# A change to a kernel

A Trainium2 kernel in raw Bass. Each change is traced through the code before it is run; then its result is given, and at the end why.

## The inputs

From the reference program:

~~~python
kernel_name = 'mk_vit_tower_d1_tok_img768_r4_7cfedf'
~~~

The reference program's inputs, by name, type and shape:

~~~text
x: float32 [64, 12, 224, 224]
L0_tok_channel_weights: float32 [12, 192]
L0_attn_w_qkv: float32 [192, 576]
L0_attn_w_proj: float32 [192, 192]
L0_attn_b_proj: float32 [192]
L0_ffn_router_w: float32 [8, 192]
L0_ffn_w1: float32 [8, 192, 768]
L0_ffn_b1: float32 [8, 768]
L0_ffn_w2: float32 [8, 768, 192]
L0_ffn_b2: float32 [8, 192]
~~~

## The kernel

This version passes the check below. Parts that the changes do not touch are left out, as marked.

~~~python
from contextlib import ExitStack
import numpy as np
import concourse.bass as bass
from concourse import mybir
ALU = mybir.AluOpType
ACT = mybir.ActivationFunctionType
F32 = mybir.dt.float32
BF16 = mybir.dt.bfloat16
I32 = mybir.dt.int32
U32 = mybir.dt.uint32
AX = mybir.AxisListType
B, C, IMG, PATCH = 64, 12, 224, 16
G = IMG // PATCH
NTOK = G * G
E = 192
HEADS, HD = 12, 16
NE, FF = 8, 768
EPS = 1e-5
IPS = 4
STEPS = B // IPS
TOK = NTOK // 2
NT = 2 * IPS
EIGHTH = PATCH * PATCH // 8
GROUPS = IPS * C // 16
NSUM = GROUPS * NTOK
U = C + 1
NF = U * (U + 1) // 2
FOFF = [sum(U - a for a in range(i)) for i in range(U)]
HV = HD + 1
NV = HEADS * HV
ATT = E + U
KA = (ATT + 1) // 2
KB = ATT - KA
RES = E + NE
ROW = E + NE + 1
T = 512
TP = T // 128
MC = FF // 128
KH = E // 2
KC = E - 128 + 1
FB = 5
TOKENS = B * NTOK
CAP = TOKENS + T
IDLE = NE * CAP
CHUNKS = 14
XSLOTS = 7
HALVES = 2
SUMS = NSUM // (CHUNKS * HALVES)
TILES_PER_STEP = 3
PRO = 4
WIDE = 2
MIDDLE = (STEPS - PRO + WIDE) * TILES_PER_STEP
TU = TP // 2
TAIL = 7
TILES = MIDDLE + TAIL * TILES_PER_STEP
# ... lines 56 to 60 left out
_C = {}
_W = 0
# ... lines 63 to 68 left out
CONSTS = _W
def constants():
    c = np.zeros((128, CONSTS), np.float32)
    def put(name, a, rows):
        o, w = _C[name]
        c[:rows, o:o + w] = np.asarray(a, np.float32).reshape(rows, w)
    put("ident", np.eye(128), 128)
    w = IPS * C
    put("mixinit", np.eye(w, 2 * w), w)
    put("spread", np.tile(np.eye(C), (1, IPS)), C)
    put("block", np.kron(np.eye(IPS), np.ones((C, C))), w)
    first = np.zeros((U, NF))
    second = np.zeros((U, NF))
    once = np.ones(NF)
    for i in range(U):
        for k in range(i, U):
            f = FOFF[i] + k - i
            first[i, f] = second[k, f] = 1
            if i == k:
                once[f] = 0.5
    put("self", np.concatenate([first * once, second], 1), U)
    put("selg", np.concatenate([first * once, second, second * once, first], 1), U)
    e00 = np.zeros((U, U))
    e00[0, 0] = 1
    put("e00", e00, U)
    wv = np.zeros((U, HEADS, HV))
    wv[0, :, HD] = 1
    put("wvinit", wv, U)
    put("iota", np.tile(np.arange(NE), (128, 1)), 128)
    put("base", np.tile(np.arange(NE) * CAP, (128, 1)), 128)
    t = np.arange(NT)
    put("ids", (t % IPS) * NTOK + (t // IPS) * TOK + np.arange(TOK)[:, None], TOK)
    put("tri", np.arange(TOK)[:, None] < np.where(np.arange(128) < TOK, np.arange(128), 0), TOK)
    pad = np.arange(TOKENS, TOKENS + T, dtype=np.int32).reshape(128, TP)
    return c, pad
STEP_ALONE = """S1 S2 P P S3 P P P P P P P P P P P S4 S5 P P P P S6.0 S6.1 S6.2 S6.3 S7.0 P P S7.1 S8.0 S8.1 S8.2 P S8.3 P
    S10 R V.0 V.1 V.2 P V.3 P P S11 P S9 Q0 Q1 P P Q2 P Q3""".split()
ORDER = [
    """S1 P P L J M2 S2 P N0 N1 N2 X0 M3 N3 P P X1 P S3 S4 P I M4 M5 P P Y N4 S5 N5""".split(),
    """M0 M1 M2 X0 S6.0 P S6.1 N0 N1 S6.2 P M3 X1 N2 P N3 P S6.3 S7.0 <A S7.1 P P S8.0 L M4 M5 J S8.1 P P P P""".split(),
    """M0 S8.2 S8.3 S10 R <A P <N4 <N5 <Y M1 M2 <I V.0 S11 N0 P X0 M3 V.1 S9 N1 V.2 N2 Q0 P V.3 X1 M4 Q1 Q2 P
       Q3 L P I P M5""".split(),
    """M0 <A <Y <N3 <N4 <N5 <J P P P M1""".split(),
]
LAST = """P S1 S2 S3 P P P P P P P P P S4 S5 P P P G0 S6.0 S6.1 S6.2 S6.3 S7.0 P S7.1 P G4 P P S8.0 S8.1 S8.2 S8.3 S10
    R V.0 V.1 V.2 P V.3 P P P S11 P G2 S9 Q0 P Q1 Q2 Q3 P G3 P P P P""".split()
TAIL_ORDER = [
    """N0 M2 X0 M3 X1 L J N1 M4 M5""".split(),
    """M0 M1 <N2 <Y M2 <N3 <N4 <N5 <I N0 N1 X0 M3 L X1 N2 J M4 I M5 <A N3 N4 N5""".split(),
    """M0 <Y <A M1 M2 X0 N0 M3 X1 N1 M4 M5 N2 L J A N3 N4 I N5 Y""".split(),
    """M0 M1""".split(),
]
PARTS = CHUNKS * HALVES
assert STEP_ALONE.count("P") == sum(o.count("P") for o in ORDER) == LAST.count("P") == PARTS
def vit_layer(nc, x, cw, w_qkv, w_proj, b_proj, router, w1, w2, b2, consts, padids, out):
    rows_d = nc.dram_tensor("rows_d", [IDLE + T, ROW], F32, kind="Internal").ap()
    b2_d = nc.dram_tensor("b2_d", [NE, 3, E], BF16, kind="Internal").ap()
    with ExitStack() as ctx:
        def sb(name, shape, dt=F32):
            return ctx.enter_context(nc.sbuf_tensor(name, shape, dt))
        def sem(name):
            return ctx.enter_context(nc.semaphore(name))
        ps = ctx.enter_context(nc.psum_tensor("ps", [128, 8, 512], F32))
# ... lines 132 to 140 left out
        b2s = sb("b2s", [NE, 3, E], BF16)
        pad = sb("pad", [128, TP, ROW])
        padi = sb("padi", [128, TP], I32)
        xbuf = sb("xbuf", [128, XSLOTS, HALVES, SUMS, EIGHTH])
# ... lines 145 to 177 left out
        sloti = sb("sloti", [TOK, 2 * NT], I32)
        rows = sb("rows", [TOK, NT, ROW])
        endi = sb("endi", [1, NE], I32)
        cons = sb("cons", [128, NE])
        pend = sb("pend", [128, NE])
        pmax = sb("pmax", [128, NE])
        pidx = sb("pidx", [128, NE], U32)
        pick = sb("pick", [128, 8])
        hotE = sb("hotE", [128, 3, NE])
        tmpE = sb("tmpE", [128, NE])
        seli = sb("seli", [1, 3, 2], I32)
        avail = sb("avail", [128, NE])
        xr = sb("xr", [128, 3, TP, ROW])
        w1a = sb("w1a", [128, 3, FF])
        w1b = sb("w1b", [KC, 3, FF])
        w2a = sb("w2a", [128, NE, MC, E])
        b2t = sb("b2t", [128, NE, E], BF16)
        xa = sb("xa", [128, 3, T])
        xb = sb("xb", [KC, 3, T])
        hid = sb("hid", [128, 3, T])
        ridx = sb("ridx", [128, 3, TP], I32)
        gmul = sb("gmul", [128, TP, NE])
        gate = sb("gate", [128, 3, TP])
        ys = sb("ys", [128, 3, TP, E])
        def part_of(t):
            flat = t.rearrange("p a b -> p (a b)") if len(t.shape) == 3 else t.rearrange("p a b c -> p (a b c)")
            used = [0]
            def view(rows, *dims):
                n = int(np.prod(dims))
                used[0] += n
                v = flat[0:rows, used[0] - n:used[0]]
                names = " ".join("abc"[:len(dims)])
                return v.rearrange(f"p ({names}) -> p {names}", **{k: d for k, d in zip("abc", dims)})
            return view
        in_hid, in_xr = part_of(hid[:]), part_of(xr[:])
        repeat = in_hid(IPS * C, IPS * C * 8)
        resT = in_hid(KH, 4, KA)
        qk = in_hid(HD, 2, HEADS, U)
        atmp = in_hid(NF, 2, NF)
        amat = in_hid(U, HEADS, U)
        afac = in_xr(NF, 2, 2 * NF).rearrange("p a (b f) -> p a b f", b=2)
        cws, cwc, rts = in_xr(C, E), in_xr(C, E), in_xr(NE, E)
        b2f = in_xr(NE, 2, E)
        gram, cwT, rtT = in_xr(C, C + IPS * C), in_xr(KH, 2, U), in_xr(KH, 2, NE)
        pos = prod[:].rearrange("p t c -> p (t c)")[:, 0:NT * NE]
        bmat = ys[0:U].rearrange("p a n e -> p (a n e)")[:, 0:HEADS * 2 * NF].rearrange("p (h f) -> p h f", h=HEADS)
        wqkv = w1a[0:KH].rearrange("p b f -> p (b f)")[:, 0:2 * 3 * E].rearrange("p (a f) -> p a f", a=2)
        def const(name, rows=128):
            o, w = _C[name]
            return cst[0:rows, o:o + w]
        d_cst, d_cw, d_w, d_b2, d_pad = sem("d_cst"), sem("d_cw"), sem("d_w"), sem("d_b2"), sem("d_pad")
        d_x = [sem(f"d_x{i}") for i in range(XSLOTS)]
        d_h1, d_scat, d_add = sem("d_h1"), sem("d_scat"), sem("d_add")
        d_rows = [sem(f"d_rows{i}") for i in range(3)]
        d_w1 = [sem(f"d_w1_{i}") for i in range(3)]
        d_w2 = sem("d_w2")
        SETUP = {
            "pool": ["zeros", "fills", "pad"],
            "dve": ["copies", "cwc", "router", "cwT", "rtT", "gram", "wide", "mix", "mixg", "b2", "amat"]
# ... lines 237 to 242 left out
        def given(engine, name, ins):
            ins.then_inc(s_set[engine], 1)
        def set_wait(eng, engine, name):
            eng.wait_ge(s_set[engine], SETUP[engine].index(name) + 1)
# ... lines 247 to 262 left out
        s_slots = sem("slots_ready")
        s_pick = sem("tile_picked")
        s_free = sem("adds_landed")
        s_idx = sem("row_numbers_kept")
        s_xt, s_xa, s_xd = sem("rows_turned"), sem("xT_by_act"), sem("xT_by_dve")
        s_h, s_hT = sem("hidden_ready"), sem("hidden_gelu")
        s_n, s_y, s_ys = sem("chunk_added"), sem("y_ready"), sem("y_scaled")
        s_gate = sem("gate_ready")
        s_avail = sem("lists_counted")
        s_waits = sem("waits_passed")
        s_ends = sem("list_ends_ready")
        NUMB, TURN, RESB = (1, 2, 0, 1), (2, 0, 1, 2), (0, 1, 2, 0)
        USES = ("M0", "M1", "M2", "X0", "M3", "X1", "M4", "M5")
        def bank(b, name):
            return 3 + (len(USES) * b + USES.index(name)) % 3
        in_tail = [False]
        at_end = [False]
        def groups(j):
            if isinstance(j, int):
                return TP if j < MIDDLE else TU
            return TU if in_tail[0] else TP
        def ybank(g, b, n):
            return 6 + n // 2 if g == TP else (0, 6, 7)[b % 3]
        def yout(g, b, n):
            return ps[:, ybank(g, b, n), (n % 2) * E:(n % 2 + 1) * E]
        def adds_before(j):
            if groups(j) == TP:
                return j * (16 * TP) + 16 * TP
            return (j - MIDDLE) * (16 * TU) + 16 * TP * (MIDDLE + 1)
        def factors(h):
            return ps[0:NF, 3 + h % FB, 0:4 * NF].rearrange("p (a b f) -> p b a f", a=2, b=2)
        now = [0, -1]
        def loads_to(ahead, each):
            return (now[0] + (now[1] + ahead) // TILES_PER_STEP) * each + each
        wv3 = const("wvinit", U).rearrange("p (h v) -> p h v", h=HEADS)
        outv = out[0:TOKENS].rearrange("(b h p) e -> b p h e", h=2, p=TOK)
        def tiles_do(eng, handlers, s=None, i=None, with_tiles=True, with_step=True, pooling=True, last=False):
            part = 0
            lists = [LAST if last else STEP_ALONE]
            if with_tiles:
                lists = TAIL_ORDER if at_end[0] else ORDER
            for b, names in enumerate(lists):
                for name in names:
                    before = name[0] == "<"
                    if name[before] in "LJMXNYAI":
                        if with_tiles and name[before] in handlers:
                            now[:] = [i, b - before]
                            handlers[name[before]](i * TILES_PER_STEP + b - before, (b - before) % 3,
                                                   *([int(name[before + 1:])] if name[before + 1:] else []))
                    elif name[0] == "P":
                        if with_step and pooling and "P" in handlers:
                            handlers["P"](s, part)
                        part += 1
                    elif with_step:
                        stage, quarter = (name.split(".") + [""])[0:2] if name[0] != "Q" else ("Q", name[1:])
                        if stage in handlers:
                            handlers[stage](s, *([int(quarter)] if quarter else []))
        def schedule(eng, handlers, before_tail=None):
            tiles_do(eng, handlers, s=0, with_tiles=False)
            with eng.Fori(1, PRO - 1) as s:
# ... lines 323 to 337 left out
        def after_first(s):
            return not isinstance(s, int) or s > 0
        def later(stage):
            return lambda s, *a: stage(s, *a) if after_first(s) else None
        def wait_first(eng, signal, value):
            eng.wait_ge(signal, value)
            eng.sem_inc(s_waits, 1)
        block = ctx.enter_context(nc.Block())
        @block.sync
        def _(sp):
            sp.dma_start(cst[:], consts).then_inc(d_cst, 16)
            def load_chunk(s, k):
                sp.dma_start(xbuf[:, k % XSLOTS].rearrange("p h n w -> p (h n w)"),
                             x[bass.ds(s * (CHUNKS * 128) + k * 128, 128)]).then_inc(d_x[k % XSLOTS], 16)
            weights = [
                (wqkv, w_qkv.rearrange("(h p) f -> p h f", p=KH)),
# ... lines 354 to 379 left out
            def P(s, p):
                k = p // HALVES + XSLOTS
                if p % HALVES == HALVES - 1 and (k < CHUNKS or steps_left[0]):
                    sp.wait_ge(s_pooled, s * PARTS + PARTS + p + 1)
                    load_chunk(s + 1 + k // CHUNKS, k % CHUNKS)
            def load_rows(j, buf, listed, first=False):
                wait_first(sp, s_pick, j + 1)
                row = sp.value_load(seli[0:1, buf, 1:2], min_val=0, max_val=IDLE)
                if not first:
                    wait_first(sp, s_xt, j * 2 - 2)
                    wait_first(sp, s_idx, j - 1)
                wait_first(sp, d_scat, listed * (32 * NT))
                sp.wait_ge(d_h1, listed * 32)
                g = groups(j)
                sp.dma_start(xr[:, buf, 0:g], rows_d[bass.ds(row, 128 * g)]
                             .rearrange("(p n) c -> p n c", n=g)).then_inc(d_rows[buf], 16)
            def load_w1(j, buf, first=False):
                e = sp.value_load(seli[0:1, buf, 0:1], min_val=0, max_val=NE - 1)
                if not first:
                    wait_first(sp, s_hT, j * MC - 2 * MC + 2)
                sp.dma_start(w1a[:, buf], w1[bass.ds(e, 1), 0:128]
                             .rearrange("b p f -> p (b f)")).then_inc(d_w1[buf], 16)
                sp.dma_start(w1b[:, buf], w1[bass.ds(e, 1), 128:128 + KC]
                             .rearrange("b p f -> p (b f)")).then_inc(d_w1[buf], 16)
            listed = [None]
            steps_left = [True]
            def L(j, b):
                load_rows(j + 2, (b + 2) % 3, listed[0])
            def J(j, b):
                load_w1(j + 2, (b + 2) % 3)
            def S10(s):
                if isinstance(s, int) and s < PRO - 1:
                    for e in range(s * NE // (PRO - 1), (s + 1) * NE // (PRO - 1)):
                        sp.dma_start(w2a[:, e].rearrange("p m f -> p (m f)"), w2[e]).then_inc(d_w2, 16)
                sp.wait_ge(s_h1, s * IPS + IPS)
                for hf in range(2):
                    sp.dma_start(outv[bass.ds(s * IPS, IPS), :, hf].rearrange("b p e -> p b e"),
                                 h1s[:, hf * IPS:(hf + 1) * IPS, 0:E]).then_inc(d_h1, 16)
            def G4(s):
                for j in range(2):
                    load_rows(j, j, PRO - 1, first=True)
                    load_w1(j, j, first=True)
# ... lines 422 to 432 left out
            for e in range(NE):
                end = sp.value_load(endi[0:1, e:e + 1], min_val=e * CAP,
                                    max_val=e * CAP + TOKENS)
                sp.dma_start(rows_d[bass.ds(end, T)].rearrange("(p n) c -> p n c", n=TP), pad[:]).then_inc(d_pad, 16)
            sp.wait_ge(d_pad, 32 + 16 * NE)
            listed[0] = STEPS
            at_end[0] = True
            for i in range(WIDE):
                tiles_do(sp, handlers, i=i + MIDDLE // TILES_PER_STEP - WIDE, with_step=False)
            in_tail[0] = True
            with sp.Fori(0, TAIL) as i:
                tiles_do(sp, handlers, i=i + MIDDLE // TILES_PER_STEP, with_step=False)
            in_tail[0] = at_end[0] = False
            sp.wait_ge(d_add, adds_before(TILES))
            for buf in range(3):
                loads = (TILES + 4 - buf) // 3
                sp.wait_ge(d_rows[buf], 16 * loads)
                sp.wait_ge(d_w1[buf], 32 * loads)
        @block.gpsimd
        def _(pool):
            pool.sem_inc(s_free, 2)
            given("pool", "zeros", nc.gpsimd.memset(pad[:], 0.0))
            nc.gpsimd.memset(phi[:, :, 0:1], 1.0)
            nc.gpsimd.memset(att[:, :, ATT - 1:ATT], 1.0)
            nc.gpsimd.memset(mask[:], 0.0)
            nc.gpsimd.memset(ones[:], 1.0)
            nc.gpsimd.memset(cwT[:, :, 0:1], 0.0)
            nc.gpsimd.memset(b2t[:], 0.0)
            given("pool", "fills", nc.gpsimd.memset(rstd1[:], 1.0))
            pool.wait_ge(d_w, 16 * 7)
            set_wait(pool, "pool", "zeros")
            given("pool", "pad", nc.gpsimd.tensor_copy(pad[:, :, ROW - 1:ROW].bitcast(I32), padi[:].unsqueeze(2)))
            def Q(s, q):
                if q == 0:
                    wait_first(pool, s_norm, s * 4 + 4)
                    wait_first(pool, s_slots, s + 1)
                for t in (2 * q, 2 * q + 1):
                    for k in range(2):
                        pool.indirect_dma_start(
                            rows_d, bass.IndirectOffsetOnAxis(ap=sloti[:, k * NT + t:k * NT + t + 1], axis=0),
                            rows[:, t, :], None).then_inc(d_scat, 16)
            def A(j, b):
                g = groups(j)
                pool.wait_ge(d_add, adds_before(j))
                pool.sem_inc(s_free, 1)
                pool.wait_ge(s_idx, j + 1)
                wait_first(pool, s_ys, j * TP + 2 * TP)
                for n in range(g):
                    pool.indirect_dma_start(
                        out, bass.IndirectOffsetOnAxis(ap=ridx[:, b, n:n + 1], axis=0),
                        ys[:, b, n, :], None, compute_op=ALU.add).then_inc(d_add, 16)
            def G0(s):
                wait_first(pool, d_pad, 32)
                for n in range(TP):
                    pool.indirect_dma_start(
                        out, bass.IndirectOffsetOnAxis(ap=padi[:, n:n + 1], axis=0),
                        pad[:, n, 0:E], None, compute_op=ALU.add).then_inc(d_add, 16)
            schedule(pool, {"Q": Q, "A": A, "G0": G0})
        @block.scalar
        def _(act):
# ... lines 493 to 506 left out
            def S3(s):
                act.wait_ge(s_g, s + 1)
                copy(gts[:].rearrange("p i f -> p (i f)"), ps[0:U, 0, 0:IPS * NF]).then_inc(s_gts, 1)
                act.wait_ge(s_phT, s + 1)
                copy(phiT[:].rearrange("p (a b) -> p a b", a=2), ps[0:NF, 1:3, 0:IPS * TOK]).then_inc(s_phTs, 1)
            def S4(s):
                act.wait_ge(s_gw, s + 1)
                copy(gws[:].rearrange("p (a b) v -> p a (b v)", a=2), ps[0:NF, 0:2, 0:2 * NV]).then_inc(s_gws, 1)
            def S5(s):
                act.wait_ge(s_u, s + 1)
                hh = HEADS // 2
                w = hh * IPS * HV
                copy(us[:, 0:hh].rearrange("p h i v -> p (h i v)"), ps[0:NF, 2, 0:w])
                copy(us[:, hh:HEADS].rearrange("p h i v -> p (h i v)"), ps[0:NF, 0, 0:w]).then_inc(s_us, 1)
            def S7(s, g):
                act.wait_ge(s_turn, s * 4 + 2 * g + 1)
                copy(attA[:, g * IPS * TOK:(g + 1) * IPS * TOK],
                     ps[0:KA, TURN[2 * g], 0:IPS * TOK]).then_inc(s_tA, 1)
            def S8(s, q):
                if q == 0:
                    if after_first(s):
                        act.wait_ge(d_h1, s * 32)
                act.wait_ge(s_res, s * 4 + q + 1)
                copy(h1s[:, 2 * q:2 * q + 2, :],
                     ps[0:TOK, RESB[q], 0:2 * RES].rearrange("p (a r) -> p a r", a=2)).then_inc(s_h1, 1)
            def V(s, q):
                if q == 0:
                    act.wait_ge(s_gap, s + 1)
                    nc.scalar.activation(th[:], gap[:], ACT.Tanh, scale=0.5).then_inc(s_th, 1)
                    if after_first(s):
                        act.wait_ge(d_scat, s * (32 * NT))
                for t in (2 * q, 2 * q + 1):
                    last = nc.scalar.activation(rows[:, t, 0:E], h1s[:, t, 0:E], ACT.Identity,
                                                bias=shift2[:, t:t + 1], scale=rstd2[:, t:t + 1])
                last.then_inc(s_norm, 1)
            def M(j, b, m):
                act.wait_ge(s_h, j * MC + m + 1)
                act.wait_ge(s_n, j * MC + m + 1)
                g = groups(j)
                nc.scalar.activation(hid[:, m % 3, 0:128 * g], ps[:, bank(b, f"M{m}"), 0:128 * g],
                                     ACT.Gelu).then_inc(s_hT, 1)
            def X(j, b, q):
                if q == 1:
                    return
                nb = (b + 1) % 3
                g = groups(j + 1)
                act.wait_ge(s_xt, j * 2 + 3)
                copy(xa[:, nb, 0:128 * g], ps[:, bank(b, "X0"), 0:128 * g]).then_inc(s_xa, 1)
            def Y(j, b):
                act.wait_ge(s_gate, j + 1)
                act.wait_ge(s_free, j + 1)
                g = groups(j)
                for i in range(g):
                    if i == 0 and g == TP:
                        act.wait_ge(s_y, j + 1)
                    elif i == g - 2:
                        act.wait_ge(s_n, j * MC + MC + 3)
                    nc.scalar.activation(ys[:, b, i, :], yout(g, b, i), ACT.Copy,
                                         scale=gate[:, b, i:i + 1]).then_inc(s_ys, TP // g)
            def G2(s):
                now[:] = [0, -1]
                X(-1, -1, 0)
            def G3(s):
                now[:] = [0, 0]
                M(0, 0, 0)
                M(0, 0, 1)
            set_wait(act, "pe", "bmat")
            given("act", "bmat", copy(bmat.rearrange("p (a b) f -> p a (b f)", b=2), ps[0:U, 0:6, 0:4 * NF]))
            for h in range(HEADS):
                set_wait(act, "pe", f"factors{h}")
                if h >= 2:
                    set_wait(act, "dve", f"score{h - 2}")
                given("act", f"factors{h}", copy(afac[:, h % 2], factors(h)[:, 1]))
                if h == 1:
                    S3(0)
                elif h == 7:
                    S4(0)
            schedule(act, {"S3": later(S3), "S4": later(S4), "S5": S5, "S7": S7, "S8": S8, "V": V, "M": M,
                           "X": X, "Y": Y, "G2": G2, "G3": G3})
        @block.tensor
        def _(pe):
            mm = nc.tensor.matmul
            ident = const("ident")
            pe.sem_inc(s_n, 3)
            def turn(dst, src):
                n = src.shape[0]
                return nc.tensor.transpose(dst, src, ident[0:n, 0:n])
            set_wait(pe, "dve", "router")
            for hf in range(2):
                cols = slice(hf * KH, (hf + 1) * KH)
                turn(ps[0:KH, 0, hf * C:(hf + 1) * C], cwc[:, cols])
                last = turn(ps[0:KH, 0, 64 + hf * NE:64 + (hf + 1) * NE], rts[:, cols])
            given("pe", "turned", last)
            set_wait(pe, "pool", "fills")
            set_wait(pe, "dve", "cwT")
            for hf in range(2):
                last = mm(ps[0:C, 2, 0:C], cwT[:, hf, 1:U], cwT[:, hf, 1:U], start=hf == 0, stop=hf == 1)
            given("pe", "gram", last)
            set_wait(pe, "dve", "gram")
# ... lines 606 to 642 left out
            def S1(s):
                pe.wait_ge(s_pooled, s * PARTS + PARTS)
                for hf in range(2):
                    for g in range(GROUPS):
                        o = g * NTOK + hf * TOK
                        last = mm(ps[0:TOK, 1, hf * 96:(hf + 1) * 96], red[:, o:o + TOK], mixg[:, g],
                                  start=g == 0, stop=g == GROUPS - 1)
                last.then_inc(s_mix, 1)
            def S3(s):
                pe.wait_ge(s_phi, s + 1)
                for i in range(IPS):
                    for hf in range(2):
                        t = hf * IPS + i
                        last = mm(ps[0:U, 0, i * NF:(i + 1) * NF], phi[:, t, 0:U], phi[:, t, :],
                                  start=hf == 0, stop=hf == 1)
                last.then_inc(s_g, 1)
                for t in range(NT):
                    last = turn(ps[0:NF, 1 + t // IPS, (t % IPS) * TOK:(t % IPS + 1) * TOK], phi[:, t, :])
                last.then_inc(s_phT, 1)
            def S4(s):
                pe.wait_ge(s_gts, s + 1)
                pe.wait_ge(s_phTs, s + 1)
                for i in range(IPS):
                    last = mm(ps[0:NF, i // 2, (i % 2) * NV:(i % 2 + 1) * NV], gts[:, i, :],
                              const("wvinit", U), start=True, stop=True)
                last.then_inc(s_gw, 1)
            def S5(s):
                pe.wait_ge(s_gws, s + 1)
                for h in range(HEADS):
                    w = IPS * HV
                    bank, o = (2, h) if h < HEADS // 2 else (0, h - HEADS // 2)
                    last = mm(ps[0:NF, bank, o * w:(o + 1) * w].rearrange("p (i v) -> p i v", i=IPS),
                              score[:, h, :], gws[:, :, h * HV:(h + 1) * HV], start=True, stop=True)
                last.then_inc(s_u, 1)
            def S6(s, q):
                if q == 0:
                    pe.wait_ge(s_us, s + 1)
                elif q == 3:
                    pe.wait_ge(s_att, s * 4 + 1)
                for t in (2 * q, 2 * q + 1):
                    last = mm(ps[0:TOK, NUMB[q], (t % 2) * NV:(t % 2 + 1) * NV],
                              phiT[:, t * TOK:(t + 1) * TOK], us[:, :, t % IPS, :], start=True, stop=True)
                    if t % 2:
                        last.then_inc(s_num, 1)
            def S7(s, g):
                for c in range(2):
                    k, w, o = 2 * g + c, (KA, KB)[c], (0, KA)[c]
                    pe.wait_ge(s_att, s * 4 + (2, 3, 4, 4)[k])
                    if k == 3:
                        pe.wait_ge(s_tA, s * 2 + 1)
                    for i in range(IPS):
                        last = turn(ps[0:w, TURN[k], i * TOK:(i + 1) * TOK], att[:, g * IPS + i, o:o + w])
                    last.then_inc(s_turn, 1)
            def S8(s, q):
                pe.wait_ge(s_tA, s * 2 + (1, 2, 2, 2)[q])
                pe.wait_ge(s_tB, s * 2 + (1, 1, 2, 2)[q])
                if q == 3:
                    pe.wait_ge(s_h1, s * 4 + 1)
                for t in (2 * q, 2 * q + 1):
                    o = ps[0:TOK, RESB[q], (t % 2) * RES:(t % 2 + 1) * RES]
                    mm(o, attA[:, t * TOK:(t + 1) * TOK], resA[:], start=True, stop=False)
                    last = mm(o, attB[:, t * TOK:(t + 1) * TOK], resB[:], start=False, stop=True)
                last.then_inc(s_res, 1)
            def S9(s):
                pe.wait_ge(s_mask, s + 1)
                w = (NT + 1) * NE
                mm(ps[:, 2, 0:w], tri[:], mask[:], start=True, stop=False)
                for k in range(1, NT + 1):
                    last = mm(ps[:, 2, k * NE:w], ones[0:TOK], mask[:, 0:w - k * NE], start=False, stop=k == NT)
                last.then_inc(s_rank, 1)
            def M(j, b, m):
                if m == 0:
                    pe.wait_ge(d_w1[b % 3], loads_to(0, 32))
                    pe.wait_ge(s_xa, j + 1)
                    pe.wait_ge(s_xd, j + 1)
                elif m == 4:
                    pe.wait_ge(s_xa, j + 2)
                else:
                    pe.wait_ge(s_hT, j * MC + {1: 1, 2: 2, 3: 4, 5: 6}[m])
                g = groups(j)
                cols = slice(m * 128, (m + 1) * 128)
                o = ps[:, bank(b, f"M{m}"), 0:128 * g]
                mm(o, w1a[:, b, cols], xa[:, b, 0:128 * g], start=True, stop=False)
                mm(o, w1b[:, b, cols], xb[:, b, 0:128 * g], start=False, stop=True).then_inc(s_h, 1)
            def X(j, b, q, first=False):
                nb = (b + 1) % 3
                if q == 0:
                    pe.wait_ge(d_rows[nb], loads_to(1, 16))
                if not first:
                    pe.wait_ge(s_hT, j * MC + (3, 5)[q])
                lo, hi = ((0, 128), (128, ROW - 1))[q]
                for n in range(groups(j + 1)):
                    last = turn(ps[0:hi - lo, bank(b, f"X{q}"), n * 128:(n + 1) * 128], xr[:, nb, n, lo:hi])
                last.then_inc(s_xt, 1)
            expert = {}
            def N(j, b, m):
                if m == 0:
                    expert[b % 3] = pe.value_load(seli[0:1, b % 3, 0:1], min_val=0, max_val=NE - 1)
                w = w2a[:, bass.ds(expert[b % 3], 1), m, :].rearrange("p a f -> p (a f)")
                pe.wait_ge(s_hT, j * MC + m + 3)
                g = groups(j)
                for n in range(g):
                    cols = slice(n * 128, (n + 1) * 128)
                    if m == 0 and n % 2 == 0:
                        pe.wait_ge(s_ys, j * TP + (n + 2 if g == TP else 0))
                        mm(ps[:, ybank(g, b, n), 0:2 * E].rearrange("p (a e) -> p a e", a=2), ones[:],
                           b2t[:, bass.ds(expert[b % 3], 1), :].to_broadcast([128, 2, E]), start=True, stop=False)
                    last = mm(yout(g, b, n), hid[:, m % 3, cols], w, start=False,
                              stop=m == MC - 1 and n % 2 == 1)
                    if m == MC - 1 and n == 1 and g == TP:
                        last.then_inc(s_y, 1)
                last.then_inc(s_n, 1)
            def G2(s):
                now[:] = [0, -1]
                X(-1, -1, 0, first=True)
                X(-1, -1, 1, first=True)
            def G3(s):
                pe.wait_ge(d_w2, 16 * NE)
                pe.wait_ge(d_b2, 32)
                now[:] = [0, 0]
                M(0, 0, 0)
                M(0, 0, 1)
            set_wait(pe, "dve", "amat")
            for h in range(HEADS):
                last = mm(ps[0:U, h // 2, (h % 2) * 2 * NF:(h % 2 + 1) * 2 * NF], amat[:, h, :],
                          const("self", U), start=True, stop=True)
            given("pe", "bmat", last)
# ... lines 770 to 788 left out
        def _(dve):
            V = nc.vector
# ... lines 791 to 793 left out
            def mark(ins, kind="step"):
                pos_[kind] += 1
                return ins.then_inc(own_sem[kind], 1)
            def own(i, kind="step", alone=False):
                wait = wait_first if alone else type(dve).wait_ge
                wait(dve, own_sem[kind], i * links[kind] + pos_[kind])
            def bc(ap, n):
                return ap.unsqueeze(len(ap.shape)).to_broadcast(list(ap.shape) + [n])
            def P(s, p, first=False):
                k, h = p // HALVES, p % HALVES
                if p == 0 and not first:
                    dve.wait_ge(s_mix, s + 1)
                if h == 0:
                    dve.wait_ge(d_x[k % XSLOTS], (s + 1) * (16 * CHUNKS // XSLOTS) + 16 * (k // XSLOTS) + 16)
                V.tensor_reduce(red[:, p * SUMS:(p + 1) * SUMS], xbuf[:, k % XSLOTS, h], AX.X,
                                ALU.add).then_inc(s_pooled, 1)
            n_set = [0]
            n_early = [0]
            def link(ins):
                n_set[0] += 1
                ins.then_inc(s_dvs, 1)
                dve.wait_ge(s_dvs, n_set[0])
            pooled = iter(range(PARTS))
            def pool_first(n):
                for _ in range(n):
                    P(-1, next(pooled), first=True)
            dve.wait_ge(d_cst, 16)
            V.tensor_copy(repeat.rearrange("p (k u) -> p k u", u=8),
                          const("ident", IPS * C)[:, 0:IPS * C].unsqueeze(2).to_broadcast([IPS * C, IPS * C, 8]))
            V.memset(xb[KC - 1:KC], 1.0)
            V.tensor_copy(base[:], const("base"))
            V.tensor_copy(cons[:], const("base"))
            V.tensor_copy(ids[:], const("ids", TOK))
            given("dve", "copies", V.tensor_copy(tri[:], const("tri", TOK)))
            dve.wait_ge(d_cw, 32)
            link(V.tensor_reduce(small[:, 0:1], cws[:], AX.X, ALU.add))
            link(V.tensor_scalar(small[:, 1:2], small[:, 0:1], -1.0 / E, None, ALU.mult))
            given("dve", "cwc", V.tensor_scalar(cwc[:], cws[:], small[:, 1:2], None, ALU.add))
            link(V.tensor_reduce(smallr[:, 0:1], rts[:], AX.X, ALU.add))
            link(V.tensor_scalar(smallr[:, 1:2], smallr[:, 0:1], -1.0 / E, None, ALU.mult))
            given("dve", "router", V.tensor_scalar(rts[:], rts[:], smallr[:, 1:2], None, ALU.add))
            pool_first(1)
            set_wait(dve, "pe", "turned")
            given("dve", "cwT", V.tensor_copy(cwT[:, :, 1:U], ps[0:KH, 0, 0:2 * C].rearrange("p (a c) -> p a c", a=2)))
            given("dve", "rtT", V.tensor_copy(rtT[:], ps[0:KH, 0, 64:64 + 2 * NE].rearrange("p (a c) -> p a c", a=2)))
            pool_first(1)
            set_wait(dve, "pe", "gram")
            given("dve", "gram", V.tensor_scalar(gram[:, 0:C], ps[0:C, 2, 0:C], 1.0 / E, None, ALU.mult))
            set_wait(dve, "pe", "wide")
            given("dve", "wide", V.tensor_copy(gram[:, C:C + IPS * C], ps[0:C, 2, 64:64 + IPS * C]))
# ... lines 844 to 857 left out
            def inverse_root(s, y, v):
                mark(V.tensor_scalar(y.bitcast(I32), v.bitcast(I32), -0.5, float(0x5f3759df), ALU.mult, ALU.add))
                own(s)
                for _ in range(3):
                    mark(V.tensor_tensor(newton[:, 0], y, y, ALU.mult))
                    own(s)
                    mark(V.scalar_tensor_tensor(out=newton[:, 1], in0=newton[:, 0], scalar=-0.5, in1=v,
                                                op0=ALU.mult, op1=ALU.mult))
                    own(s)
                    mark(V.scalar_tensor_tensor(out=y, in0=newton[:, 1], scalar=1.5, in1=y,
                                                op0=ALU.add, op1=ALU.mult))
                    own(s)
# ... lines 870 to 890 left out
            def S6(s, q):
                dve.wait_ge(s_num, s * 4 + q + 1)
                num = ps[0:TOK, NUMB[q], 0:2 * NV].rearrange("p (a h v) -> p a h v", a=2, h=HEADS)
                if q:
                    dve.wait_ge(s_att, s * 4 + q)
                mark(V.reciprocal(rden[:].unsqueeze(3), num[:, :, :, HD:HV]))
                own(s)
                V.tensor_tensor(att[:, 2 * q:2 * q + 2, 0:E].rearrange("p a (h d) -> p a h d", h=HEADS),
                                num[:, :, :, 0:HD], bc(rden[:], HD), ALU.mult).then_inc(s_att, 1)
            def S7(s, g):
                dve.wait_ge(s_turn, s * 4 + 2 * g + 2)
                V.tensor_copy(attB[:, g * IPS * TOK:(g + 1) * IPS * TOK],
                              ps[0:KB, TURN[2 * g + 1], 0:IPS * TOK]).then_inc(s_tB, 1)
            def S8(s, q):
                dve.wait_ge(s_h1, s * 4 + q + 1)
                for t in (2 * q, 2 * q + 1):
                    V.bn_stats(stats[:, t, :], h1s[:, t, 0:E])
                    last = V.max(top[:, t, :], h1s[:, t, E:RES])
                mark(last)
# ... lines 910 to 925 left out
            def R(s):
                inverse_root(s, rstd2[:], var2[:])
                V.scalar_tensor_tensor(out=shift2[:].unsqueeze(2), in0=mv[:, :, 0:1], scalar=-1.0,
                                       in1=rstd2[:].unsqueeze(2), op0=ALU.mult, op1=ALU.mult)
                V.tensor_tensor(gap[:], gap[:], rstd2[:], ALU.mult).then_inc(s_gap, 1)
# ... lines 931 to 960 left out
            def count_rows(n):
                V.tensor_copy(avail[:], base[:]).then_inc(s_avail, 1)
                wait_first(dve, s_avail, n)
            primed = []
            def S1(s):
                pos_["step"] = 0
                if primed:
                    count_rows(s - PRO + 2)
            def L(j, b):
                nb = (b + 2) % 3
                pos_["pick"] = 0
                def then(ins, alone=False):
                    mark(ins, "pick")
                    own(j + 2, "pick", alone)
# ... lines 975 to 977 left out
                V.tensor_copy(pick[:, 0:1], pidx[:, 0:1])
                then(V.tensor_scalar(pick[:, 1:2], pmax[:, 0:1], 0.0, None, ALU.is_le))
                then(V.tensor_scalar(hotE[:, nb], const("iota"), pick[:, 0:1], None, ALU.is_equal))
                then(V.tensor_tensor(tmpE[:], hotE[:, nb], cons[:], ALU.mult))
                V.tensor_reduce(pick[:, 2:3], tmpE[:], AX.X, ALU.add)
                then(V.scalar_tensor_tensor(out=cons[:], in0=hotE[:, nb], scalar=float(128 * groups(j + 2)), in1=cons[:],
                                            op0=ALU.mult, op1=ALU.add))
                then(V.tensor_scalar(pick[:, 3:4], pick[:, 2:3], -1.0, float(IDLE), ALU.mult, ALU.add))
                then(V.scalar_tensor_tensor(out=pick[:, 4:5], in0=pick[:, 3:4], scalar=pick[:, 1:2],
                                            in1=pick[:, 2:3], op0=ALU.mult, op1=ALU.add))
                V.tensor_copy(seli[0:1, nb, 0:1], pick[0:1, 0:1])
                V.tensor_copy(seli[0:1, nb, 1:2], pick[0:1, 4:5]).then_inc(s_pick, 1)
                assert pos_["pick"] == links["pick"], pos_
            def X(j, b, q, first=False):
                nb = (b + 1) % 3
                g = groups(j + 1)
                if q == 0:
                    dve.wait_ge(d_rows[nb], loads_to(1, 16))
                    if not first:
                        dve.wait_ge(s_gate, j + 1)
                    mark(V.tensor_tensor(gmul[:, 0:g], xr[:, nb, 0:g, E:E + NE],
                                         hotE[:, nb].unsqueeze(1).to_broadcast([128, g, NE]), ALU.mult), "gate")
                    pos_["gate"] = 1
                    own(j + 1, "gate")
                    V.tensor_reduce(gate[:, nb, 0:g], gmul[:, 0:g], AX.X, ALU.add).then_inc(s_gate, 1)
                else:
                    dve.wait_ge(s_xt, j * 2 + 4)
                    V.tensor_copy(xb[0:KC - 1, nb, 0:128 * g],
                                  ps[0:KC - 1, bank(b, "X1"), 0:128 * g]).then_inc(s_xd, 1)
            def I(j, b):
                nb = (b + 1) % 3
                dve.wait_ge(s_free, j + 2)
                g = groups(j + 1)
                V.tensor_copy(ridx[:, nb, 0:g].unsqueeze(2),
                              xr[:, nb, 0:g, ROW - 1:ROW].bitcast(I32)).then_inc(s_idx, 1)
            def G0(s):
                count_rows(1)
                L(-2, -2)
                L(-1, -1)
            def G2(s):
                now[:] = [0, -1]
                primed.append(True)
                X(-1, -1, 0, first=True)
                X(-1, -1, 1)
                I(-1, -1)
            def list_ends():
                V.tensor_copy(endi[:], base[0:1, :]).then_inc(s_ends, 1)
                count_rows(STEPS - PRO + 2)
# ... lines 1026 to 1033 left out
            for h in range(HEADS):
                if h in (2, 4, 6, 8, 10):
                    for _ in range(3 if h == 2 else 1):
                        P(0, n_early[0])
                        n_early[0] += 1
# ... lines 1039 to 1043 left out
            set_wait(dve, "dve", f"score{HEADS - 1}")
            given("dve", "score", V.tensor_scalar(score[0:1, :, 0:1], score[0:1, :, 0:1], 0.5, None, ALU.add))
            def P_left(s, p):
                if after_first(s) or p >= n_early[0]:
                    P(s, p)
            schedule(dve, {"P": P_left, "S1": later(S1), "S2": later(S2), "S6": S6, "S7": S7, "S8": S8, "S10": S10, "R": R,
                           "S11": S11, "S9": S9, "L": L, "X": X, "I": I, "G0": G0, "G2": G2},
                     before_tail=list_ends)
    return nc
_INS = ["x", "L0_tok_channel_weights", "L0_attn_w_qkv", "L0_attn_w_proj", "L0_attn_b_proj", "L0_ffn_router_w",
        "L0_ffn_w1", "L0_ffn_w2", "L0_ffn_b2"]
def kernel(**inputs):
    import concourse.bacc as bacc
    from concourse.bass_utils import run_bass_kernel_spmd as run
    nc = bacc.Bacc("TRN2", target_bir_lowering=False, num_devices=1)
    arrays, args = {}, []
    def give(name, a):
        arrays[name] = np.ascontiguousarray(a)
        args.append(nc.dram_tensor(name, arrays[name].shape, mybir.dt.from_np(arrays[name].dtype),
                                   kind="ExternalInput").ap())
    for name in _INS:
        a = np.asarray(inputs[name])
        if name == "L0_ffn_w1":
            a = np.concatenate([a, np.asarray(inputs["L0_ffn_b1"])[:, None]], 1)
        elif name == "L0_ffn_w2":
            a = a.reshape(NE, MC, 128, E).transpose(0, 2, 1, 3).reshape(NE, 128, MC * E)
        elif name == "x":
            a = a.reshape(STEPS, GROUPS, 16, G, 8, 2, G, PATCH).transpose(0, 2, 4, 1, 3, 6, 5, 7)
            a = a.reshape(STEPS, 128, CHUNKS, HALVES * SUMS * EIGHTH).transpose(0, 2, 1, 3)
            a = a.reshape(STEPS * CHUNKS * 128, HALVES * SUMS * EIGHTH)
        give(name, a)
    for name, a in zip(("consts", "padids"), constants()):
        give(name, a)
    args.append(nc.dram_tensor("result", (TOKENS + T, E), F32, kind="ExternalOutput").ap())
    vit_layer(nc, *args)
    got = run(nc, [arrays], core_ids=[0]).results[0]["result"]
    return got[:TOKENS].reshape(B, NTOK, E)
~~~

## The check

Each version is built for the chip and then run in the instruction-level simulator with its race detector on. The run must end, and the outputs must be finite and agree with the reference within bounds. A version can fail by a data race, a semaphore race, a deadlock, NaN or inf, wrong values, a read of memory that it has not written, or a refusal by the build. The simulator fills memory that was never written with NaN and refuses most reads of bytes that still belong to an earlier tile.

## Change 1, to the kernel above

~~~diff
--- before.py
+++ after.py
@@ -37,7 +37,8 @@
 TP = T // 128
 MC = FF // 128
 KH = E // 2
-KC = E - 128 + 1
+KC = E - 128
+W1W = FF + FF // 2 + MC
 FB = 5
 TOKENS = B * NTOK
 CAP = TOKENS + T
@@ -188,12 +189,11 @@
         seli = sb("seli", [1, 3, 2], I32)
         avail = sb("avail", [128, NE])
         xr = sb("xr", [128, 3, TP, ROW])
-        w1a = sb("w1a", [128, 3, FF])
-        w1b = sb("w1b", [KC, 3, FF])
+        w1r = sb("w1r", [128, 3, W1W])
         w2a = sb("w2a", [128, NE, MC, E])
         b2t = sb("b2t", [128, NE, E], BF16)
         xa = sb("xa", [128, 3, T])
-        xb = sb("xb", [KC, 3, T])
+        xb = sb("xb", [128, 3, T])
         hid = sb("hid", [128, 3, T])
         ridx = sb("ridx", [128, 3, TP], I32)
         gmul = sb("gmul", [128, TP, NE])
@@ -221,7 +221,7 @@
         gram, cwT, rtT = in_xr(C, C + IPS * C), in_xr(KH, 2, U), in_xr(KH, 2, NE)
         pos = prod[:].rearrange("p t c -> p (t c)")[:, 0:NT * NE]
         bmat = ys[0:U].rearrange("p a n e -> p (a n e)")[:, 0:HEADS * 2 * NF].rearrange("p (h f) -> p h f", h=HEADS)
-        wqkv = w1a[0:KH].rearrange("p b f -> p (b f)")[:, 0:2 * 3 * E].rearrange("p (a f) -> p a f", a=2)
+        wqkv = w1r[0:KH].rearrange("p b f -> p (b f)")[:, 0:2 * 3 * E].rearrange("p (a f) -> p a f", a=2)
         def const(name, rows=128):
             o, w = _C[name]
             return cst[0:rows, o:o + w]
@@ -272,7 +272,7 @@
         s_waits = sem("waits_passed")
         s_ends = sem("list_ends_ready")
         NUMB, TURN, RESB = (1, 2, 0, 1), (2, 0, 1, 2), (0, 1, 2, 0)
-        USES = ("M0", "M1", "M2", "X0", "M3", "X1", "M4", "M5")
+        USES = ("M0", "M1", "M2", "M3", "X0", "X1", "M4", "M5")
         def bank(b, name):
             return 3 + (len(USES) * b + USES.index(name)) % 3
         in_tail = [False]
@@ -397,9 +397,7 @@
                 e = sp.value_load(seli[0:1, buf, 0:1], min_val=0, max_val=NE - 1)
                 if not first:
                     wait_first(sp, s_hT, j * MC - 2 * MC + 2)
-                sp.dma_start(w1a[:, buf], w1[bass.ds(e, 1), 0:128]
-                             .rearrange("b p f -> p (b f)")).then_inc(d_w1[buf], 16)
-                sp.dma_start(w1b[:, buf], w1[bass.ds(e, 1), 128:128 + KC]
+                sp.dma_start(w1r[:, buf], w1[bass.ds(e, 1)]
                              .rearrange("b p f -> p (b f)")).then_inc(d_w1[buf], 16)
             listed = [None]
             steps_left = [True]
@@ -447,7 +445,7 @@
             for buf in range(3):
                 loads = (TILES + 4 - buf) // 3
                 sp.wait_ge(d_rows[buf], 16 * loads)
-                sp.wait_ge(d_w1[buf], 32 * loads)
+                sp.wait_ge(d_w1[buf], 16 * loads)
         @block.gpsimd
         def _(pool):
             pool.sem_inc(s_free, 2)
@@ -544,14 +542,15 @@
                 act.wait_ge(s_n, j * MC + m + 1)
                 g = groups(j)
                 nc.scalar.activation(hid[:, m % 3, 0:128 * g], ps[:, bank(b, f"M{m}"), 0:128 * g],
-                                     ACT.Gelu).then_inc(s_hT, 1)
+                                     ACT.Gelu, bias=w1r[:, b, W1W - MC + m:W1W - MC + m + 1]).then_inc(s_hT, 1)
             def X(j, b, q):
-                if q == 1:
-                    return
                 nb = (b + 1) % 3
                 g = groups(j + 1)
-                act.wait_ge(s_xt, j * 2 + 3)
-                copy(xa[:, nb, 0:128 * g], ps[:, bank(b, "X0"), 0:128 * g]).then_inc(s_xa, 1)
+                act.wait_ge(s_xt, j * 2 + q + 3)
+                if q == 0:
+                    copy(xa[:, nb, 0:128 * g], ps[:, bank(b, "X0"), 0:128 * g]).then_inc(s_xa, 1)
+                else:
+                    copy(xb[KC:128, nb, 0:128 * g], ps[KC:128, bank(b, "X1"), 0:128 * g]).then_inc(s_xa, 1)
             def Y(j, b):
                 act.wait_ge(s_gate, j + 1)
                 act.wait_ge(s_free, j + 1)
@@ -566,6 +565,7 @@
             def G2(s):
                 now[:] = [0, -1]
                 X(-1, -1, 0)
+                X(-1, -1, 1)
             def G3(s):
                 now[:] = [0, 0]
                 M(0, 0, 0)
@@ -711,28 +711,32 @@
                     last = mm(ps[:, 2, k * NE:w], ones[0:TOK], mask[:, 0:w - k * NE], start=False, stop=k == NT)
                 last.then_inc(s_rank, 1)
             def M(j, b, m):
-                if m == 0:
-                    pe.wait_ge(d_w1[b % 3], loads_to(0, 32))
-                    pe.wait_ge(s_xa, j + 1)
-                    pe.wait_ge(s_xd, j + 1)
-                elif m == 4:
-                    pe.wait_ge(s_xa, j + 2)
-                else:
-                    pe.wait_ge(s_hT, j * MC + {1: 1, 2: 2, 3: 4, 5: 6}[m])
+                if m % 2:
+                    return
                 g = groups(j)
-                cols = slice(m * 128, (m + 1) * 128)
-                o = ps[:, bank(b, f"M{m}"), 0:128 * g]
-                mm(o, w1a[:, b, cols], xa[:, b, 0:128 * g], start=True, stop=False)
-                mm(o, w1b[:, b, cols], xb[:, b, 0:128 * g], start=False, stop=True).then_inc(s_h, 1)
+                for c in (m, m + 1):
+                    if c == 0:
+                        pe.wait_ge(d_w1[b % 3], loads_to(0, 16))
+                        pe.wait_ge(s_xa, j * 2 + 2)
+                        pe.wait_ge(s_xd, j + 1)
+                    elif c == 5:
+                        pe.wait_ge(s_xa, j * 2 + 3)
+                    else:
+                        pe.wait_ge(s_hT, j * MC + {1: 1, 2: 2, 3: 3, 4: 6}[c])
+                    mm(ps[:, bank(b, f"M{c}"), 0:128 * g], w1r[:, b, c * 128:(c + 1) * 128], xa[:, b, 0:128 * g],
+                       start=True, stop=False)
+                for c in (m, m + 1):
+                    rows_of = slice(c % 2 * KC, (c % 2 + 1) * KC)
+                    mm(ps[:, bank(b, f"M{c}"), 0:128 * g], w1r[rows_of, b, FF + m * 64:FF + (m + 2) * 64],
+                       xb[rows_of, b, 0:128 * g], start=False, stop=True).then_inc(s_h, 1)
             def X(j, b, q, first=False):
                 nb = (b + 1) % 3
                 if q == 0:
                     pe.wait_ge(d_rows[nb], loads_to(1, 16))
                 if not first:
-                    pe.wait_ge(s_hT, j * MC + (3, 5)[q])
-                lo, hi = ((0, 128), (128, ROW - 1))[q]
+                    pe.wait_ge(s_hT, j * MC + (4, 5)[q])
                 for n in range(groups(j + 1)):
-                    last = turn(ps[0:hi - lo, bank(b, f"X{q}"), n * 128:(n + 1) * 128], xr[:, nb, n, lo:hi])
+                    last = turn(ps[:, bank(b, f"X{q}"), n * 128:(n + 1) * 128], xr[:, nb, n, q * KC:q * KC + 128])
                 last.then_inc(s_xt, 1)
             expert = {}
             def N(j, b, m):
@@ -820,7 +824,6 @@
             dve.wait_ge(d_cst, 16)
             V.tensor_copy(repeat.rearrange("p (k u) -> p k u", u=8),
                           const("ident", IPS * C)[:, 0:IPS * C].unsqueeze(2).to_broadcast([IPS * C, IPS * C, 8]))
-            V.memset(xb[KC - 1:KC], 1.0)
             V.tensor_copy(base[:], const("base"))
             V.tensor_copy(cons[:], const("base"))
             V.tensor_copy(ids[:], const("ids", TOK))
@@ -1002,8 +1005,7 @@
                     V.tensor_reduce(gate[:, nb, 0:g], gmul[:, 0:g], AX.X, ALU.add).then_inc(s_gate, 1)
                 else:
                     dve.wait_ge(s_xt, j * 2 + 4)
-                    V.tensor_copy(xb[0:KC - 1, nb, 0:128 * g],
-                                  ps[0:KC - 1, bank(b, "X1"), 0:128 * g]).then_inc(s_xd, 1)
+                    V.tensor_copy(xb[0:KC, nb, 0:128 * g], ps[KC:128, bank(b, "X1"), 0:128 * g]).then_inc(s_xd, 1)
             def I(j, b):
                 nb = (b + 1) % 3
                 dve.wait_ge(s_free, j + 2)
@@ -1064,7 +1066,9 @@
     for name in _INS:
         a = np.asarray(inputs[name])
         if name == "L0_ffn_w1":
-            a = np.concatenate([a, np.asarray(inputs["L0_ffn_b1"])[:, None]], 1)
+            side = a[:, 128:].reshape(NE, KC, MC // 2, 2, 128).transpose(0, 3, 1, 2, 4).reshape(NE, 128, FF // 2)
+            bias = np.asarray(inputs["L0_ffn_b1"]).reshape(NE, MC, 128).transpose(0, 2, 1)
+            a = np.concatenate([a[:, 0:128], side, bias], 2)
         elif name == "L0_ffn_w2":
             a = a.reshape(NE, MC, 128, E).transpose(0, 2, 1, 3).reshape(NE, 128, MC * E)
         elif name == "x":
~~~

### Trace

1. The diff, in its order.
- Constants: `KC` goes from 65 to 64, and `W1W = 768 + 384 + 6 = 1158` is new.
- SBUF: `w1r [128,3,1158]` replaces `w1a` and `w1b`. `xb` becomes 128 partitions. `wqkv` now views `w1r`.
- `USES`: X0 moves behind M3, so banks 3 to 5 are handed out differently.
- SP: one weight DMA per tile, with 16 on `d_w1[buf]` instead of 32; the end wait follows.
- ACT: Gelu takes a bias column of `w1r`. `X` now also copies X1 rows 64:128 into `xb[64:128]`, giving two `s_xa` per tile. `G2` gains a call.
- PE: `M` does chunks m and m+1 at even m, with new `s_hT` and `s_xa` counts. `X` waits (4,5) and transposes columns 0:128 and 64:192.
- DVE: the memset of ones is gone, and `xb[0:64]` is copied from PSUM rows 64:128.
- Host: `w1` is repacked as main, side and bias.

2. Layout. Side weights go (NE,64,3,2,128) to (NE,2,64,3,128), so partition half*64+k, column pair*128+col holds chunk 2*pair+half. PE reads `w1r[rows_of, b, FF + m * 64:FF + (m + 2) * 64]`: m=2, c=3 gives rows 64:128, columns 896:1024, which is pair 1, half 1. Bias column 1152+m is chunk m. The widths 768+384+6 fill the row exactly. Both halves of `xb` receive features 128..191, since transpose q=1 covers columns 64:192 and rows 64:128 are kept. The values agree.

3. Space and first writers. Weights fall from 4608 to 3474 floats per partition. `wqkv` needs 1152 of them. `xb[0:64]` is written by DVE and `xb[64:128]` by ACT before M0, which waits for `s_xd >= j+1` and `s_xa >= 2j+2`. The removed ones row was the bias row, replaced by the Gelu bias operand, a [128,1] pointer. No unwritten byte is left here.

4. Does anything protect the bias column from the next load? `load_w1(j+2)` waits for `s_hT >= 6j+2`. The starting value of `s_hT` is in an omitted part. It can be fixed from the old code: chunk m of tile j is Gelu number 6j+m+1, while N waits for 6j+m+3. In `TAIL_ORDER[2]`, N5 precedes the next tile's M0 in list 3, so a smaller start than 2 would hang the passing code; a larger one would let N read `hid` early. The start is therefore 2. The load waits for all Gelus of tile j-1, the last reader of that buffer, bias included. `d_w1` at 16 per load matches `loads_to(0, 16)`.

5. Bank reuse under the new `USES`, b=0: M0 3, M1 4, M2 5, M3 3, X0 4, X1 5, M4 3, M5 4. M3 reuses M0's bank: real Gelu 6j+1, wait 6j+3. X0 follows M1: 6j+4. X1 follows M2: 6j+5. M4 follows M3: 6j+6. M5 follows X0: `s_xa >= 2j+3`. M0 follows X1: both copies counted. At `G2`, X0 is in bank 5 and X1 in bank 3; tile 0's M0 waits for all three copies. Every reuse is covered.

6. The side matmuls use row halves 0:64 and 64:128. Could two row tiles meet in one bank? Within one `M` call chunk m goes to M{m}'s bank and m+1 to M{m+1}'s, which differ, and the mains span all rows; a chunk of the other half enters a bank only after PE's wait for the Gelu that read it. No unordered meeting.

7. ACT and DVE X1 copies: `act.wait_ge(s_xt, j * 2 + q + 3)` with q=1 and `dve.wait_ge(s_xt, j * 2 + 4)` are the same value, and both then read `ps[KC:128, bank(b, "X1"), ...]`. Nothing orders them. The Trainium skill's page "PSUM — Partial Sum Buffer" counts two engines reading one bank and quadrant at once as a collision, read against read included. This is a real hazard from `G2` on; whether the reads overlap depends on timing, and whether the check's detector flags two reads is not shown.

8. Does merging the chunks still fit the issue order in `ORDER`? PE M2 now includes c=3, which waits for Gelu M0 of the same tile. ACT's M0 waits for `s_n >= 6j+1`; with `pe.sem_inc(s_n, 3)`, that is N3 of tile j-1. List 0 (middle): M0 was issued in the previous list 3, followed by `<N3 <N4 <N5`. List 1: N4 and N5 of the previous tile end list 0. List 2: N3 is in list 1, and `<N4 <N5` stand before M2. List 3's M0 merges c=1, which waits only for M4 of the previous tile, whose Gelu needs N1. The middle runs through.

9. The same in `TAIL_ORDER`. List 0 is `N0 M2 X0 M3 X1 L J N1 M4 M5`; all N of the preceding tile were issued before it, so c=3 passes there. M4's c=4 needs Gelu M3, which needs N0; that is done too. List 1 is `M0 M1 <N2 <Y M2 <N3 <N4 <N5 ...`. Here PE reaches M2 before `<N3`. SP's printed loop enters these lists at i = 42/3 - 2 = 12, so list 1 has j=37.
- PE: M0 gives chunks 0 and 1; c=1 waits for Gelu M4 of tile 36, whose N1 is done. `<N2` is tile 36's third N. The total of N is now 6*36+3 = 219, so `s_n` = 222.
- PE M2, c=2: `s_hT >= 224`, Gelu M5 of tile 36. ACT's M5 needs `s_n >= 222`, so it passes.
- PE M2, c=3: `{1: 1, 2: 2, 3: 3, 4: 6}` gives `s_hT >= 225`, which is Gelu M0 of tile 37.
- ACT M0 of tile 37: `act.wait_ge(s_n, j * MC + m + 1)` = 223. It has 222. The missing increment is `<N3`, which stands after M2 on PE.

10. Can anything else supply either count? `s_n` is incremented only by `N` and the opening 3; `s_hT` only by `M` on ACT after its start. The old M2 waited for 224 alone, and the old M3 stood after `<N3 <N4 <N5 N0 N1 X0`, so the cycle did not exist. Both waits are fixed in instruction order on their engines, hence no timing avoids it. The body of `schedule` is partly omitted, but SP's printed end phase shows that these lists are used, and ACT must share them.

11. Weighing. The X1 read pair is possible earlier, but it depends on overlap and on what the detector counts. The tail cycle is certain: PE waits for tile 37's first Gelu, ACT waits for tile 36's N3 behind it. The forecast is that the run stops at the first tail pass with PE and ACT waiting on each other.

Verdict before the run: it deadlocks (chance of passing: 4 in 100).

### Result

The version failed with a data race.

~~~text
PsumBankConflict: PSUM bank conflict (core 0): DVE READ(ps) and the earlier Activation READ(ps) both use PSUM bank 3, partitions 64-95, and nothing orders them: the earlier instruction is Activation instruction #101 and engine DVE is only synchronized with Activation instructions through #91.
Prior Instruction I-2209 : ACT TensorCopy wait:S[rows_turned]>=2 out=[dt.float32@xb_set+98304:[[1536, 64], [1, 512]]] in=[dt.float32@ps_set+263680:[[4096, 64], [1, 512]]]  update:S[xT_by_act]++1
Current Instruction I-6497 : DVE TensorCopy wait:S[rows_turned]>=2 out=[dt.float32@xb_set:[[1536, 64], [1, 512]]] in=[dt.float32@ps_set+263680:[[4096, 64], [1, 512]]]  update:S[xT_by_dve]++1
~~~

## Trying a fix

Step 7 found this: the Activation and DVE reads of bank 3, partitions 64-95, share `rows_turned` >= 2, the X1 pair in `G2`. One copy must wait for the other. Step 9's cycle stays hidden behind it, so tail M2 must also follow `<N3`.

~~~diff
--- before.py
+++ after.py
@@ -116,5 +116,5 @@
 TAIL_ORDER = [
     """N0 M2 X0 M3 X1 L J N1 M4 M5""".split(),
-    """M0 M1 <N2 <Y M2 <N3 <N4 <N5 <I N0 N1 X0 M3 L X1 N2 J M4 I M5 <A N3 N4 N5""".split(),
+    """M0 M1 <N2 <Y <N3 M2 <N4 <N5 <I N0 N1 X0 M3 L X1 N2 J M4 I M5 <A N3 N4 N5""".split(),
     """M0 <Y <A M1 M2 X0 N0 M3 X1 N1 M4 M5 N2 L J A N3 N4 I N5 Y""".split(),
     """M0 M1""".split(),
@@ -1005,5 +1005,5 @@
                     V.tensor_reduce(gate[:, nb, 0:g], gmul[:, 0:g], AX.X, ALU.add).then_inc(s_gate, 1)
                 else:
-                    dve.wait_ge(s_xt, j * 2 + 4)
+                    dve.wait_ge(s_xa, j * 2 + 4)
                     V.tensor_copy(xb[0:KC, nb, 0:128 * g], ps[KC:128, bank(b, "X1"), 0:128 * g]).then_inc(s_xd, 1)
             def I(j, b):
~~~

ACT's X1 copy for tile j+1 brings `s_xa` to 2j+4, after its own wait for the transposes, so DVE reads once both are done. ACT's X1 copy needs nothing that DVE issues after X1. In the tail, N3 gives ACT 223, Gelu M0 gives PE 225, and M2 proceeds. The main risk is an omitted line that depends on the old counts, or a fault that only a longer run shows; both look smaller than the closed faults. Chance of passing: 85 in 100.

The patched version passed the check.

The run confirms that both hunks together end without a race or a deadlock; the patched version was not run on a chip. The patch cures the fault: DVE's read of the X1 bank now follows ACT's, and PE issues N3 before the merged M2. It gives up the overlap of the two X1 copies. The new order in `TAIL_ORDER` was not tested alone, so its need rests on step 9's count. That count uses the start of `s_hT`, which step 4 inferred, and the end phase of `schedule`, which step 10 inferred from SP's; both stand in left-out lines.

## Why change 1 failed

The rule is from the Trainium skill's page "PSUM — Partial Sum Buffer": two engines in one bank × quadrant at once collide, a ScalarE read against a VectorE read included. The check applies it to accesses that nothing orders.

In the kernel before the change only DVE copied X1 out of PSUM, and ACT's X0 was in another bank.

A chip would be exposed too. Both copies wait for the same count and nothing keeps them apart, so they can overlap; the page measured error 1004 and wrong data for such reads. Not run here.

The trace in hindsight. Step 7 had the exact pair and the skill's rule. Its remark that the text does not show whether the detector flags two reads was true of the check as printed, which names only "a data race". The false step is 11: it made the pair depend on overlap, ranked it as merely possible, and forecast a stop at the first tail pass. For this detector a missing order suffices, and overlap need not be shown. `G2` also runs before any tail pass, so this fault is met first, long before tile 37.

The cycle of steps 9 and 10 recounts correctly, but the failing run did not reach it, and no run shows it.

To carry over. Check that something orders any two of TensorE, ScalarE and VectorE that use one PSUM bank and quadrant, even if both only read; a copy out of PSUM that is split or duplicated over ACT and DVE can make such a pair. Two waits on the same semaphore value give no such order, and an unordered pair early in the run is met before a later deadlock.
